# A change to a kernel

A Trainium2 kernel in raw Bass. Each change is traced through the code before it is run; then its result is given, and at the end why.

## The inputs

From the reference program:

~~~python
kernel_name = 'mk_macaron_d1_jaxref_r8_b9f0d4'
~~~

The reference program's inputs, by name, type and shape:

~~~text
L0_attn_x: float32 [4, 512, 128]
L0_attn_Wq: float32 [128, 128]
L0_attn_Wv: float32 [128, 128]
L0_attn_Wo: float32 [128, 128]
L0_attn_Wg: float32 [128, 128]
L0_attn_beta: float32 [16]
L0_attn_ln_gamma: float32 [128]
L0_attn_ln_beta: float32 [128]
L0_ffn_w_router: float32 [128, 8]
L0_ffn_w1: float32 [8, 128, 512]
L0_ffn_b1: float32 [8, 512]
L0_ffn_w2: float32 [8, 512, 128]
L0_ffn_b2: float32 [8, 128]
~~~

## The kernel

This version passes the check below. Lines that stand in the diff are not repeated here, as marked.

~~~python
from contextlib import ExitStack
import concourse.bass as bass
from concourse import mybir
ALU = mybir.AluOpType
ACT = mybir.ActivationFunctionType
AX_X = mybir.AxisListType.X
F32 = mybir.dt.float32
F16 = mybir.dt.float16
I32 = mybir.dt.int32
P = 128
H = 128
T = 2048
NT = T // P
SEQ = 512
NG = T // SEQ
TG = SEQ // P
E = 8
F = 512
FC = F // P
NJ = NT + E - 1
# ... lines 21 to 28 stand in the diff
    with ExitStack() as ctx:
        def sb(name, shape, dt=F32):
            return ctx.enter_context(nc.sbuf_tensor(name, shape, dt))
        def bank(name):
            return ctx.enter_context(nc.psum_tensor(name, [P, 512], F32))
        def sem(name):
# ... lines 35 to 44 stand in the diff
        XN = sb("XN", [P, NT, H])
        XNT = sb("XNT", [P, NG, SEQ])
        W1 = sb("W1", [P, E, W1C])
        W2 = sb("W2", [P, E, FC * H])
        B2 = sb("B2", [P, E, H])
        AW = sb("AW", [P, A_END])
        CST = sb("CST", [P, C_END])
        ident = CST[:, C_ID:C_ID + P]
        bns = sb("bns", [P, TG, 6])
        mv = sb("mv", [P, NT, 2])
# ... lines 55 to 95 stand in the diff
        decay_t = sb("decay_t", [P, 1])
        decay = sb("decay", [P, 1])
        decay_row = sb("decay_row", [P, SEQ])
        gb_half = sb("gb_half", [P, 2])
        state = sb("state", [P, 2, SEQ])
        yq = sb("yq", [P, 2, SEQ])
        th = sb("th", [P, 2, SEQ])
        gate2 = sb("gate2", [P, 2, SEQ])
        sq = sb("sq", [P, 2, SEQ])
        dg = sb("dg", [P, 2, SEQ])
        bg = sb("bg", [P, 2, SEQ])
        vary = sb("vary", [P, 2, TG])
        rstd_y = sb("rstd_y", [P, 2, TG])
        psT = [bank("psT0"), bank("psT1")]
        psH = [bank("psH0"), bank("psH1")]
        psY = [bank("psY0"), bank("psY1")]
        psR = bank("psR")
        psX = bank("psX")
        psV, psQ, psG, psD = psH[0], psH[1], psY[0], psY[1]
        x_in = sems("x_in", NG)
        w1_in, w2_in, b2_in, aw_in, cst_in = sem("w1_in"), sem("w2_in"), sem("b2_in"), sem("aw_in"), sem("cst_in")
        order = sem("order")
        nh_set = sem("nh_set")
        var_sb, rstd_sb, xn_sb = sems("var_sb", 3), sems("rstd_sb", 3), sems("xn_sb", 3)
        xt_ps, xt_sb = sems("xt_ps", 3), sems("xt_sb", 3)
# ... lines 121 to 126 stand in the diff
        xg_ps, xg_sb, w1_sb, h_ps = sems("xg_ps", 2), sems("xg_sb", 2), sems("w1_sb", 2), sems("h_ps", 2)
        h_sb, y_ps, y_sb = sems("h_sb", 2), sems("y_ps", 2), sems("y_sb", 2)
        dt_sb, decay_sb = sem("dt_sb"), sem("decay_sb")
        v_ps, q_ps, g_ps, scan_sb, yq_sb = sem("v_ps"), sem("q_ps"), sem("g_ps"), sem("scan_sb"), sem("yq_sb")
        d_ps, th_sb, gate_sb, sq_sb, dg_sb, bg_sb = (sem("d_ps"), sem("th_sb"), sem("gate_sb"), sem("sq_sb"),
                                                     sem("dg_sb"), sem("bg_sb"))
        vy_ps, o_ps, vy_sb, ry_sb, x2_sb = sem("vy_ps"), sem("o_ps"), sem("vy_sb"), sem("ry_sb"), sem("x2_sb")
        fin_sb, done = sem("fin_sb"), sem("done")
        def ring_count(j, r):
            return (j - r) * (16 // RING) + 16
        def ring_total(r):
            return 16 * len(range(r, NJ, RING))
        block = ctx.enter_context(nc.Block())
        @block.sync
        def _(sp):
            for g in range(NG):
                sp.dma_start(X[:, g * TG:(g + 1) * TG, :], x_rows[:, g * TG:(g + 1) * TG, :]).then_inc(x_in[g], 16)
                if g == 0:
                    sp.dma_start(CST[:, :], const).then_inc(cst_in, 16)
                    sp.dma_start(AW[:, :], attn).then_inc(aw_in, 16)
# ... lines 147 to 166 stand in the diff
            sp.wait_ge(done, 16 * NG)
        @block.gpsimd
        def _(pool):
            nc.gpsimd.memset(neg_half[:, :], -0.5).then_inc(nh_set, 1)
            pool.wait_ge(nh_set, 1)
# ... lines 172 to 215 stand in the diff
                act.wait_ge(xt_ps[n], g + 1)
                nc.scalar.copy(XNT[:, g, :], psT[g % 2][:, :]).then_inc(xt_sb[n], 1)
# ... lines 218 to 235 stand in the diff
            def square(b):
                act.wait_ge(d_ps, b + 1)
                nc.scalar.activation(sq[:, b % 2, :], psD[:, :], ACT.Square).then_inc(sq_sb, 1)
            def beta_gate(b):
                act.wait_ge(gate_sb, b + 1)
                nc.scalar.activation(bg[:, b % 2, :], gate2[:, b % 2, :], ACT.Copy,
                                     scale=gb_half[:, 1:2]).then_inc(bg_sb, 1)
            act.wait_ge(aw_in, 16)
            nc.scalar.activation(decay_t[:, :], AW[:, A_DECAY:A_DECAY + 1], ACT.Tanh, scale=0.5).then_inc(dt_sb, 1)
            for g in range(NG):
                evacuate(0, g)
# ... lines 247 to 282 stand in the diff
                pe.wait_ge(cnt_sb[k], 1)
# ... lines 284 to 289 stand in the diff
                                            start=(t == 0), stop=(t == NT - 1))
                last.then_inc(row_ps[k], 1)
# ... lines 292 to 302 stand in the diff
                    pe.wait_ge(y_sb[k], j - 1)
                e = pe.value_load(expert_of_tile[0:1, bass.ds(j, 1)], min_val=0, max_val=E - 1)
                for c in range(FC):
                    pe.wait_ge(h_sb[k], j * FC + (c + 1))
                    last = nc.tensor.matmul(psY[u][:, 0:H], hid[:, u, c * P:(c + 1) * P],
                                            W2[:, bass.ds(e, 1), c * H:(c + 1) * H].rearrange("p e n -> p (e n)"),
                                            start=(c == 0), stop=(c == FC - 1))
                last.then_inc(y_ps[k], 1)
            def ffn(k):
                pe.wait_ge(exp_sb[k], 1)
                turn(k, 0, 0)
                turn(k, 1, 1)
# ... lines 315 to 321 stand in the diff
                end = (NJ - 2) - (NJ - 2) % RING
                with pe.Fori(1, end // RING) as q:
                    for r in range(RING):
# ... lines 325 to 331 stand in the diff
                pe.wait_ge(xt_sb[1], b + 1)
                for bank_, col, sem_, free in ((psV, A_V, v_ps, scan_sb), (psQ, A_Q, q_ps, yq_sb),
                                               (psG, A_G, g_ps, gate_sb)):
                    if b:
                        pe.wait_ge(free, b)
                    nc.tensor.matmul(bank_[:, :], AW[:, col:col + H], XNT[:, b, :],
                                     start=True, stop=True).then_inc(sem_, 1)
            def centre(b):
                pe.wait_ge(yq_sb, b + 1)
                if b:
                    pe.wait_ge(dg_sb, b)
                nc.tensor.matmul(psD[:, :], CST[:, C_CENTER:C_CENTER + P], yq[:, b % 2, :],
# ... lines 344 to 349 stand in the diff
                last.then_inc(vy_ps, 1)
                if b:
                    pe.wait_ge(x2_sb, b)
                pe.wait_ge(dg_sb, b + 1)
                for i in range(TG):
                    nc.tensor.matmul(psR[:, i * P:(i + 1) * P], dg[:, b % 2, i * P:(i + 1) * P],
                                     AW[:, A_O:A_O + H], start=True, stop=True)
                pe.wait_ge(bg_sb, b + 1)
                for i in range(TG):
                    last = nc.tensor.matmul(psX[:, i * P:(i + 1) * P], bg[:, b % 2, i * P:(i + 1) * P],
                                            AW[:, A_O:A_O + H], start=True, stop=True)
# ... lines 361 to 392 stand in the diff
        def _(dve):
            steps = [0]
            def step(ins):
                steps[0] += 1
                ins.then_inc(order, 1)
                dve.wait_ge(order, steps[0])
            def over(ap, n):
                return ap.unsqueeze(2).broadcast_to([ap.shape[0], ap.shape[1], n])
            def rows(ap, n):
                return ap.unsqueeze(1).broadcast_to([ap.shape[0], n, ap.shape[1]])
            v = nc.vector
            def ln_stats(n, g):
                for i in range(TG):
                    last = v.bn_stats(bns[:, i, :], X[:, g * TG + i, :])
                step(last)
# ... lines 408 to 413 stand in the diff
                dve.wait_ge(rstd_sb[n], g + 1)
                for t in range(g * TG, (g + 1) * TG):
# ... lines 416 to 476 stand in the diff
                    dve.wait_ge(y_out[k][r], ring_count(j, r) - 16)
                dve.wait_ge(y_ps[k], j + 1)
                v.tensor_tensor(ys[:, r, :], psY[r % 2][:, 0:H],
# ... lines 480 to 504 stand in the diff
                return last
            def ffn_then_stats(b):
                step(add_ffn(0, b))
                ln_stats(1, b)
            def attend(b):
                u = b % 2
                dve.wait_ge(v_ps, b + 1)
                v.tensor_tensor_scan(state[:, u, :], decay_row[:, :], psV[:, :], 0.0,
                                     ALU.mult, ALU.add).then_inc(scan_sb, 1)
                dve.wait_ge(scan_sb, b + 1)
                dve.wait_ge(q_ps, b + 1)
                v.tensor_tensor(yq[:, u, :], psQ[:, :], state[:, u, :], ALU.mult).then_inc(yq_sb, 1)
                dve.wait_ge(th_sb, b + 1)
                v.scalar_tensor_tensor(gate2[:, u, :], th[:, u, :], 1.0, psG[:, :], ALU.add,
                                       ALU.mult).then_inc(gate_sb, 1)
                dve.wait_ge(gate_sb, b + 1)
                dve.wait_ge(d_ps, b + 1)
                dve.wait_ge(sq_sb, b + 1)
                v.scalar_tensor_tensor(dg[:, u, :], psD[:, :], gb_half[:, 0:1], gate2[:, u, :], ALU.mult,
                                       ALU.mult).then_inc(dg_sb, 1)
            def var_y(b):
                dve.wait_ge(vy_ps, b + 1)
                v.tensor_scalar(vary[:, b % 2, :], psT[b % 2][:, 0:TG], 1.0 / H, EPS, ALU.mult,
                                ALU.add).then_inc(vy_sb, 1)
            def add_attention(b):
                dve.wait_ge(o_ps, b + 1)
                dve.wait_ge(ry_sb, b + 1)
                for i in range(TG):
                    t = b * TG + i
                    last = v.scalar_tensor_tensor(X[:, t, :], psR[:, i * P:(i + 1) * P], rstd_y[:, b % 2, i:i + 1],
                                                  X[:, t, :], ALU.mult, ALU.add)
                step(last)
                chunk = X[:, b * TG:(b + 1) * TG, :].rearrange("p t h -> p (t h)")
# ... lines 538 to 556 stand in the diff
            ffn(0)
# ... lines 558 to 585 stand in the diff
                add_ffn(1, g).then_inc(fin_sb, 1)
def kernel(**inputs):
    import numpy as np
    import concourse.bacc as bacc
    from concourse.bass_utils import run_bass_kernel_spmd
    a = {n: np.asarray(v) for n, v in inputs.items()}
    w1 = a["L0_ffn_w1"].transpose(1, 0, 2)
    b1 = a["L0_ffn_b1"].reshape(E, FC, P).transpose(2, 0, 1)
    w2 = a["L0_ffn_w2"].reshape(E, FC, P, H).transpose(2, 0, 1, 3)
    attn = np.concatenate([a["L0_attn_Wq"].T, a["L0_attn_Wv"].T, a["L0_attn_Wg"].T, a["L0_attn_Wo"].T,
                           a["L0_attn_ln_gamma"][:, None], a["L0_attn_ln_beta"][:, None],
                           np.repeat(a["L0_attn_beta"], H // a["L0_attn_beta"].shape[0])[:, None],
                           a["L0_ffn_w_router"]], axis=1)
    const = np.zeros((P, C_END), np.float32)
    const[:, C_ID:C_ID + P] = np.eye(P)
    const[:, C_TRI:C_TRI + P] = np.triu(np.ones((P, P)), 1)
    const[:, C_ONE:C_ONE + P] = 1.0
    const[:, C_CENTER:C_CENTER + P] = np.eye(P) - 1.0 / H
# ... lines 604 to 610 stand in the diff
        "w2": np.ascontiguousarray(w2.reshape(P, E * F)),
        "b2": np.ascontiguousarray(a["L0_ffn_b2"].reshape(E * H)),
        "attn": np.ascontiguousarray(attn),
        "const": const,
    }
    nc = bacc.Bacc("TRN2", target_bir_lowering=False, num_devices=1)
    args = [nc.dram_tensor(n, v.shape, mybir.dt.from_np(v.dtype), kind="ExternalInput").ap()
            for n, v in arrays.items()]
    out = nc.dram_tensor("out", (T, H), F32, kind="ExternalOutput").ap()
    program(nc, *args, out)
    r = run_bass_kernel_spmd(nc, [arrays], core_ids=[0])
    return r.results[0]["out"].reshape(a["L0_attn_x"].shape)
~~~

## The check

Each version is built for the chip and then run in the instruction-level simulator with its race detector on. The run must end, and the outputs must be finite and agree with the reference within bounds. A version can fail by a data race, a semaphore race, a deadlock, NaN or inf, wrong values, a read of memory that it has not written, or a refusal by the build. The simulator fills memory that was never written with NaN and refuses most reads of bytes that still belong to an earlier tile.

## Change 1, to the kernel above

~~~diff
--- before.py
+++ after.py
@@ -21,8 +21,10 @@
 RING = 4
 W1C = F + FC
 EPS = 1e-5
+ROUND = 1.5 * 2.0 ** 23
 C_ID, C_TRI, C_ONE, C_CENTER, C_IOTA, C_DEC, C_MASK, C_TOK = 0, 128, 256, 384, 512, 640, 648, 776
-C_END = C_TOK + NT
+C_LANE = C_TOK + NT
+C_END = C_LANE + 1
 A_Q, A_V, A_G, A_O, A_GAMMA, A_BETA, A_DECAY, A_ROUTER = 0, 128, 256, 384, 512, 513, 514, 515
 A_END = A_ROUTER + E
 def program(nc, x, w1, w2, b2, attn, const, out):
@@ -35,10 +37,10 @@
             return ctx.enter_context(nc.semaphore(name))
         def sems(name, n):
             return [sem(f"{name}{i}") for i in range(n)]
-        xn_dram = nc.dram_tensor("xn_rows", [T, H], F32, kind="Internal").ap()
-        y_dram = nc.dram_tensor("y_slots", [NJ * P, H], F32, kind="Internal").ap()
-        xn_rows = xn_dram.rearrange("(p t) h -> p t h", t=NT)
-        y_rows = y_dram.rearrange("(j p) h -> p j h", p=P)
+        xn_dram = nc.dram_tensor("xn_rows", [T + P, H], F32, kind="Internal").ap()
+        y_dram = nc.dram_tensor("y_rows", [T + P, H], F32, kind="Internal").ap()
+        xn_rows = xn_dram[0:T, :].rearrange("(p t) h -> p t h", t=NT)
+        y_rows = y_dram[0:T, :].rearrange("(p t) h -> p t h", t=NT)
         x_rows = x.rearrange("(t p) h -> p t h", p=P)
         out_rows = out.rearrange("(t p) h -> p t h", p=P)
         X = sb("X", [P, NT, H])
@@ -55,41 +57,41 @@
         vare = sb("vare", [P, NT])
         rstd = sb("rstd", [P, NT])
         neg_half = sb("neg_half", [P, TG])
+        nmr = sb("nmr", [P, NT])
+        nmean = sb("nmean", [P, NT])
+        iota16 = sb("iota16", [P, P], F16)
+        tok_i = sb("tok_i", [P, NT], I32)
+        logits = sb("logits", [P, NT, E])
         rmax = sb("rmax", [P, NT])
         z = sb("z", [P, NT, E])
         ez = sb("ez", [P, NT, E])
         ssum = sb("ssum", [P, NT])
-        rsum = sb("rsum", [P, NT])
-        prob = sb("prob", [P, NT, E])
-        pmax = sb("pmax", [P, NT])
+        prob = sb("prob", [P, NT])
         half_w = sb("half_w", [P, NT])
         key = sb("key", [P, NT, E])
         kmax = sb("kmax", [P, NT])
         oh = sb("oh", [P, E, NT])
         cnt = sb("cnt", [P, E])
         run = sb("run", [P, E, NT])
-        tot_i = sb("tot_i", [P, E], I32)
-        tiles_i = sb("tiles_i", [P, E], I32)
-        tiles_f = sb("tiles_f", [P, E])
-        end_t = sb("end_t", [P, E])
-        base_t = sb("base_t", [P, E])
-        base_s = sb("base_s", [P, E])
+        part = sb("part", [P, 2 * E, NT])
+        tiles_r = sb("tiles_r", [P, E])
+        tiles = sb("tiles", [P, 1 + E])
+        ends = sb("ends", [P, 1 + E])
+        base = sb("base", [P, E])
         slot_f = sb("slot_f", [P, NT])
         slot_i = sb("slot_i", [P, NT], I32)
         lane_i = sb("lane_i", [P, NT], I32)
         tile_i = sb("tile_i", [P, NT], I32)
-        lane_f = sb("lane_f", [P, NT])
-        tile_f = sb("tile_f", [P, NT])
         lane_oh = sb("lane_oh", [P, NT, P], F16)
-        tile_oh = sb("tile_oh", [P, NT, NJ])
         tile_tok = sb("tile_tok", [P, NT, NJ], F16)
+        unused = sb("unused", [P, NJ])
         row_of_slot = sb("row_of_slot", [P, NJ], I32)
         past = sb("past", [P, NJ, E])
         exp_f = sb("exp_f", [P, NJ])
         expert_of_tile = sb("expert_of_tile", [P, NJ], I32)
         xg = sb("xg", [P, RING, H])
-        xgt = sb("xgt", [P, 2, P])
-        w1c = sb("w1c", [P, 2, W1C])
+        xgt = sb("xgt", [P, RING, P])
+        w1c = sb("w1c", [P, RING, W1C])
         hid = sb("hid", [P, 2, F])
         ys = sb("ys", [P, RING, H])
         yt = sb("yt", [P, NT, H])
@@ -121,6 +123,8 @@
         logit_ps, z_sb, ez_sb, cnt_sb = sems("logit_ps", 2), sems("z_sb", 2), sems("ez_sb", 2), sems("cnt_sb", 2)
         pref_ps, hot_sb, row_ps, row_sb = sems("pref_ps", 2), sems("hot_sb", 2), sems("row_ps", 2), sems("row_sb", 2)
         exp_sb, xn_out = sems("exp_sb", 2), sems("xn_out", 2)
+        logit_sb, slot_sb, tile_sb = sems("logit_sb", 2), sems("slot_sb", 2), sems("tile_sb", 2)
+        pow_sb, spare_out, tok_sb = sem("pow_sb"), sem("spare_out"), sem("tok_sb")
         xg_in = [sems(f"xg_in{k}_", RING) for k in range(2)]
         y_out = [sems(f"y_out{k}_", RING) for k in range(2)]
         yt_in = [sems(f"yt_in{k}_", NG) for k in range(2)]
@@ -147,20 +151,18 @@
             sp.dma_start(W1[:, :, :].rearrange("p e n -> p (e n)"), w1).then_inc(w1_in, 16)
             sp.dma_start(W2[:, :, :].rearrange("p e n -> p (e n)"), w2).then_inc(w2_in, 16)
             sp.dma_start(B2[:, :, :].rearrange("p e n -> p (e n)"), b2.partition_broadcast(P)).then_inc(b2_in, 16)
+            sp.wait_ge(cst_in, 16)
+            sp.dma_start(xn_dram[T:T + P, :], ident).then_inc(spare_out, 16)
             for k in range(2):
                 for g in range(NG):
                     sp.wait_ge(xn_sb[2 * k], g + 1)
                     sp.dma_start(xn_rows[:, g * TG:(g + 1) * TG, :],
                                  XN[:, g * TG:(g + 1) * TG, :]).then_inc(xn_out[k], 16)
-                def store(j, r):
-                    sp.wait_ge(y_sb[k], j + 1)
-                    sp.dma_start(y_rows[:, bass.ds(j, 1), :].rearrange("p j h -> p (j h)"),
-                                 ys[:, r, :]).then_inc(y_out[k][r], 16)
-                with sp.Fori(0, NJ // RING) as q:
-                    for r in range(RING):
-                        store(q * RING + r, r)
-                for j in range(NJ - NJ % RING, NJ):
-                    store(j, j % RING)
+                for r in range(RING):
+                    sp.wait_ge(y_out[k][r], ring_total(r))
+                for g in range(NG):
+                    sp.dma_start(yt[:, g * TG:(g + 1) * TG, :],
+                                 y_rows[:, g * TG:(g + 1) * TG, :]).then_inc(yt_in[k][g], 16)
             for g in range(NG):
                 sp.wait_ge(fin_sb, g + 1)
                 sp.dma_start(out_rows[:, g * TG:(g + 1) * TG, :], X[:, g * TG:(g + 1) * TG, :]).then_inc(done, 16)
@@ -172,44 +174,49 @@
             def rsqrt_x(n, g):
                 c = slice(g * TG, (g + 1) * TG)
                 pool.wait_ge(var_sb[n], g + 1)
-                nc.gpsimd.tensor_tensor(rstd[:, c], vare[:, c], neg_half[:, :], ALU.pow).then_inc(rstd_sb[n], 1)
+                nc.gpsimd.tensor_tensor(rstd[:, c], vare[:, c], neg_half[:, :], ALU.pow).then_inc(pow_sb, 1)
+                pool.wait_ge(pow_sb, n * NG + g + 1)
+                nc.gpsimd.tensor_tensor(nmr[:, c], nmean[:, c], rstd[:, c], ALU.mult).then_inc(rstd_sb[n], 1)
             def rsqrt_y(b):
                 pool.wait_ge(vy_sb, b + 1)
                 nc.gpsimd.tensor_tensor(rstd_y[:, b % 2, :], vary[:, b % 2, :], neg_half[:, :],
                                         ALU.pow).then_inc(ry_sb, 1)
-            def gather_slots(k):
+            def tile_hots(k):
+                pool.wait_ge(slot_sb[k], 1)
+                for t in range(NT):
+                    last = nc.gpsimd.tensor_scalar(tile_tok[:, t, :], iota16[:, 0:NJ], tile_i[:, t:t + 1],
+                                                   tok_i[:, t:t + 1], ALU.is_equal, ALU.mult)
+                last.then_inc(tile_sb[k], 1)
+            def ffn(k):
                 pool.wait_ge(row_sb[k], 1)
                 pool.wait_ge(xn_out[k], 16 * NG)
-                for j in range(NJ):
+                def gather(j):
                     if j >= RING:
                         pool.wait_ge(xg_ps[k], j - RING + 1)
                     pool.indirect_dma_start(out=xg[:, j % RING, :], out_offset=None, in_=xn_dram,
                                             in_offset=bass.IndirectOffsetOnAxis(ap=row_of_slot[:, j:j + 1], axis=0)
                                             ).then_inc(xg_in[k][j % RING], 16)
-            def all_stored(k):
-                for r in range(RING):
-                    pool.wait_ge(y_out[k][r], ring_total(r))
-            def gather_tokens(k, g):
-                for t in range(g * TG, (g + 1) * TG):
-                    pool.indirect_dma_start(out=yt[:, t, :], out_offset=None, in_=y_dram,
-                                            in_offset=bass.IndirectOffsetOnAxis(ap=slot_i[:, t:t + 1], axis=0)
-                                            ).then_inc(yt_in[k][g], 16)
+                for j in range(RING):
+                    gather(j)
+                for j in range(NJ):
+                    pool.wait_ge(y_sb[k], j + 1)
+                    pool.indirect_dma_start(out=y_dram, in_=ys[:, j % RING, :], in_offset=None,
+                                            out_offset=bass.IndirectOffsetOnAxis(ap=row_of_slot[:, j:j + 1], axis=0)
+                                            ).then_inc(y_out[k][j % RING], 16)
+                    if j + RING < NJ:
+                        gather(j + RING)
             for g in range(NG):
                 rsqrt_x(0, g)
-            gather_slots(0)
-            all_stored(0)
-            gather_tokens(0, 0)
-            for g in range(1, NG):
-                gather_tokens(0, g)
-                rsqrt_x(1, g - 1)
-            rsqrt_x(1, NG - 1)
+            tile_hots(0)
+            pool.wait_ge(spare_out, 16)
+            ffn(0)
+            for g in range(NG):
+                rsqrt_x(1, g)
             for b in range(NG):
                 rsqrt_y(b)
                 rsqrt_x(2, b)
-            gather_slots(1)
-            all_stored(1)
-            for g in range(NG):
-                gather_tokens(1, g)
+            tile_hots(1)
+            ffn(1)
         @block.scalar
         def _(act):
             def evacuate(n, g):
@@ -218,18 +225,25 @@
             def softmax_exp(k):
                 act.wait_ge(z_sb[k], 1)
                 nc.scalar.activation(ez[:, :, :], z[:, :, :], ACT.Exp).then_inc(ez_sb[k], 1)
-            def hidden(k, j, u):
+            def normalise(n, g):
+                act.wait_ge(rstd_sb[n], g + 1)
+                for t in range(g * TG, (g + 1) * TG):
+                    last = nc.scalar.activation(XN[:, t, :], X[:, t, :], ACT.Identity, scale=rstd[:, t:t + 1],
+                                                bias=nmr[:, t:t + 1])
+                last.then_inc(xn_sb[n], 1)
+            def hidden(k, j, r):
+                u = r % 2
                 act.wait_ge(h_ps[k], j + 1)
                 act.wait_ge(w1_sb[k], j + 1)
                 for c in range(FC):
                     nc.scalar.activation(hid[:, u, c * P:(c + 1) * P], psH[u][:, c * P:(c + 1) * P], ACT.Relu,
-                                         bias=w1c[:, u, F + c:F + c + 1]).then_inc(h_sb[k], 1)
+                                         bias=w1c[:, r, F + c:F + c + 1]).then_inc(h_sb[k], 1)
             def ffn(k):
-                with act.Fori(0, NJ // 2) as q:
-                    for u in range(2):
-                        hidden(k, q * 2 + u, u)
-                for j in range(NJ - NJ % 2, NJ):
-                    hidden(k, j, j % 2)
+                with act.Fori(0, NJ // RING) as q:
+                    for r in range(RING):
+                        hidden(k, q * RING + r, r)
+                for j in range(NJ - NJ % RING, NJ):
+                    hidden(k, j, j % RING)
             def tanh_gate(b):
                 act.wait_ge(g_ps, b + 1)
                 nc.scalar.activation(th[:, b % 2, :], psG[:, :], ACT.Tanh, scale=0.5).then_inc(th_sb, 1)
@@ -247,36 +261,49 @@
             softmax_exp(0)
             ffn(0)
             act.wait_ge(decay_sb, 1)
+            normalise(1, 0)
             evacuate(1, 0)
+            normalise(1, 1)
             tanh_gate(0)
             evacuate(1, 1)
-            for b in range(NG):
-                square(b)
-                beta_gate(b)
-                if b + 1 < NG:
-                    tanh_gate(b + 1)
-                if b + 2 < NG:
-                    evacuate(1, b + 2)
-                if b == NG - 2:
-                    evacuate(2, 0)
-            for g in range(1, NG):
-                evacuate(2, g)
+            square(0)
+            beta_gate(0)
+            normalise(1, 2)
+            tanh_gate(1)
+            evacuate(1, 2)
+            normalise(1, 3)
+            square(1)
+            beta_gate(1)
+            tanh_gate(2)
+            evacuate(1, 3)
+            normalise(2, 0)
+            square(2)
+            beta_gate(2)
+            evacuate(2, 0)
+            tanh_gate(3)
+            normalise(2, 1)
+            square(3)
+            beta_gate(3)
+            evacuate(2, 1)
+            normalise(2, 2)
+            evacuate(2, 2)
+            normalise(2, 3)
+            evacuate(2, 3)
             softmax_exp(1)
             ffn(1)
         @block.tensor
         def _(pe):
-            def transpose_x(n, g):
+            def transpose_x(n, g, bank_read=None):
                 pe.wait_ge(xn_sb[n], g + 1)
-                if g >= 2:
-                    pe.wait_ge(xt_sb[n], g - 1)
+                if bank_read:
+                    pe.wait_ge(*bank_read)
                 for i in range(TG):
                     last = nc.tensor.transpose(psT[g % 2][:, i * P:(i + 1) * P], XN[:, g * TG + i, :], ident)
                 last.then_inc(xt_ps[n], 1)
             def route(k, g):
                 pe.wait_ge(xt_sb[2 * k], g + 1)
                 for i in range(TG):
-                    t = g * TG + i
-                    last = nc.tensor.matmul(psR[:, t * E:(t + 1) * E], XNT[:, g, i * P:(i + 1) * P],
+                    last = nc.tensor.matmul(psT[g % 2][:, i * E:(i + 1) * E], XNT[:, g, i * P:(i + 1) * P],
                                             AW[:, A_ROUTER:A_ROUTER + E], start=True, stop=True)
                 last.then_inc(logit_ps[k], 1)
             def slot_table(k):
@@ -284,6 +311,7 @@
                 nc.tensor.matmul(psX[:, 0:E], CST[:, C_TRI:C_TRI + P], cnt[:, :], start=True, stop=True)
                 nc.tensor.matmul(psX[:, E:2 * E], CST[:, C_ONE:C_ONE + P], cnt[:, :],
                                  start=True, stop=True).then_inc(pref_ps[k], 1)
+                pe.wait_ge(tile_sb[k], 1)
                 pe.wait_ge(hot_sb[k], 1)
                 for t in range(NT):
                     last = nc.tensor.matmul(psX[:, 2 * E:2 * E + NJ], lane_oh[:, t, :], tile_tok[:, t, :],
@@ -292,11 +320,13 @@
             def turn(k, j, r):
                 pe.wait_ge(xg_in[k][r], ring_count(j, r))
                 nc.tensor.transpose(psT[r % 2][:, 0:P], xg[:, r, :], ident).then_inc(xg_ps[k], 1)
-            def up(k, j, u):
+            def up(k, j, r):
+                u = r % 2
+                pe.wait_ge(w1_sb[k], j + 1)
                 pe.wait_ge(xg_sb[k], j + 1)
                 for c in range(FC):
-                    last = nc.tensor.matmul(psH[u][:, c * P:(c + 1) * P], w1c[:, u, c * P:(c + 1) * P],
-                                            xgt[:, u, :], start=True, stop=True)
+                    last = nc.tensor.matmul(psH[u][:, c * P:(c + 1) * P], w1c[:, r, c * P:(c + 1) * P],
+                                            xgt[:, r, :], start=True, stop=True)
                 last.then_inc(h_ps[k], 1)
             def down(k, j, u, reused):
                 if reused:
@@ -315,7 +345,7 @@
                 up(k, 0, 0)
                 def steady(s, r, reused):
                     turn(k, s + 2, (r + 2) % RING)
-                    up(k, s + 1, (r + 1) % 2)
+                    up(k, s + 1, (r + 1) % RING)
                     down(k, s, r % 2, reused)
                 for s in range(RING):
                     steady(s, s, s >= 2)
@@ -325,7 +355,7 @@
                         steady(q * RING + r, r, True)
                 for s in range(end, NJ - 2):
                     steady(s, s % RING, True)
-                up(k, NJ - 1, (NJ - 1) % 2)
+                up(k, NJ - 1, (NJ - 1) % RING)
                 down(k, NJ - 2, (NJ - 2) % 2, True)
                 down(k, NJ - 1, (NJ - 1) % 2, True)
             def project(b):
@@ -344,6 +374,8 @@
                                  start=True, stop=True).then_inc(d_ps, 1)
             def project_out(b):
                 pe.wait_ge(sq_sb, b + 1)
+                if b >= 2:
+                    pe.wait_ge(logit_sb[1], b - 1)
                 for i in range(TG):
                     last = nc.tensor.matmul(psT[b % 2][:, i:i + 1], sq[:, b % 2, i * P:(i + 1) * P],
                                             CST[:, C_ONE:C_ONE + 1], start=True, stop=True)
@@ -361,32 +393,39 @@
                 last.then_inc(o_ps, 1)
             pe.wait_ge(cst_in, 16)
             pe.wait_ge(aw_in, 16)
-            for g in range(NG):
-                transpose_x(0, g)
+            transpose_x(0, 0)
+            transpose_x(0, 1)
+            for g in range(NG):
                 route(0, g)
+                if g + 2 < NG:
+                    transpose_x(0, g + 2, (logit_sb[0], g + 1))
             slot_table(0)
             pe.wait_ge(w2_in, 16)
             ffn(0)
             transpose_x(1, 0)
             project(0)
             transpose_x(1, 1)
-            for b in range(NG):
-                centre(b)
-                if b + 1 < NG:
-                    project(b + 1)
-                project_out(b)
-                if b + 2 < NG:
-                    pe.wait_ge(vy_sb, b + 1)
-                    transpose_x(1, b + 2)
-                if b == NG - 2:
-                    pe.wait_ge(vy_sb, b + 1)
-                    transpose_x(2, 0)
-            pe.wait_ge(vy_sb, NG)
-            for g in range(1, NG):
-                transpose_x(2, g)
-            pe.wait_ge(x2_sb, NG)
-            for g in range(NG):
-                route(1, g)
+            centre(0)
+            project(1)
+            project_out(0)
+            transpose_x(1, 2, (vy_sb, 1))
+            centre(1)
+            project(2)
+            project_out(1)
+            transpose_x(1, 3, (vy_sb, 2))
+            centre(2)
+            transpose_x(2, 0)
+            project(3)
+            route(1, 0)
+            project_out(2)
+            centre(3)
+            transpose_x(2, 1)
+            route(1, 1)
+            project_out(3)
+            transpose_x(2, 2, (vy_sb, 3))
+            route(1, 2)
+            transpose_x(2, 3, (vy_sb, 4))
+            route(1, 3)
             slot_table(1)
             ffn(1)
         @block.vector
@@ -408,6 +447,7 @@
                 for i in range(TG):
                     last = v.bn_aggr(mv[:, g * TG + i, :], bns[:, i, :])
                 step(last)
+                v.tensor_scalar(nmean[:, g * TG:(g + 1) * TG], mv[:, g * TG:(g + 1) * TG, 0], -1.0, None, ALU.mult)
                 v.tensor_scalar(vare[:, g * TG:(g + 1) * TG], mv[:, g * TG:(g + 1) * TG, 1], EPS, None,
                                 ALU.add).then_inc(var_sb[n], 1)
             def ln_apply(n, g):
@@ -416,61 +456,61 @@
                     last = v.tensor_scalar(XN[:, t, :], X[:, t, :], mv[:, t, 0:1], rstd[:, t:t + 1],
                                            ALU.subtract, ALU.mult)
                 last.then_inc(xn_sb[n], 1)
+            def keep_logits(k, g):
+                dve.wait_ge(logit_ps[k], g + 1)
+                v.tensor_copy(logits[:, g * TG:(g + 1) * TG, :].rearrange("p t e -> p (t e)"),
+                              psT[g % 2][:, 0:TG * E]).then_inc(logit_sb[k], 1)
             def routing(k):
-                dve.wait_ge(logit_ps[k], NG)
-                logits = psR[:, 0:NT * E].rearrange("p (t e) -> p t e", e=E)
-                step(v.tensor_reduce(rmax[:, :], logits, AX_X, ALU.max))
-                v.tensor_tensor(z[:, :, :], logits, over(rmax[:, :], E), ALU.subtract).then_inc(z_sb[k], 1)
-                dve.wait_ge(ez_sb[k], 1)
-                step(v.tensor_reduce(ssum[:, :], ez[:, :, :], AX_X, ALU.add))
-                step(v.reciprocal(rsum[:, :], ssum[:, :]))
-                step(v.tensor_tensor(prob[:, :, :], ez[:, :, :], over(rsum[:, :], E), ALU.mult))
-                step(v.tensor_reduce(pmax[:, :], prob[:, :, :], AX_X, ALU.max))
-                v.tensor_scalar(half_w[:, :], pmax[:, :], 0.5, None, ALU.mult)
-                step(v.tensor_tensor(key[:, :, :], prob[:, :, :], over(pmax[:, :], E), ALU.is_equal))
-                step(v.tensor_tensor(key[:, :, :], key[:, :, :], rows(CST[:, C_DEC:C_DEC + E], NT), ALU.mult))
+                dve.wait_ge(logit_sb[k], NG)
+                step(v.tensor_reduce(rmax[:, :], logits[:, :, :], AX_X, ALU.max))
+                v.tensor_tensor(z[:, :, :], logits[:, :, :], over(rmax[:, :], E), ALU.subtract).then_inc(z_sb[k], 1)
+                dve.wait_ge(z_sb[k], 1)
+                step(v.scalar_tensor_tensor(key[:, :, :], z[:, :, :], 0.0, rows(CST[:, C_DEC:C_DEC + E], NT),
+                                            ALU.is_equal, ALU.mult))
                 step(v.tensor_reduce(kmax[:, :], key[:, :, :], AX_X, ALU.max))
                 step(v.tensor_tensor(oh[:, :, :].rearrange("p e t -> p t e"), key[:, :, :], over(kmax[:, :], E),
                                      ALU.is_equal))
                 v.tensor_reduce(cnt[:, :], oh[:, :, :], AX_X, ALU.add).then_inc(cnt_sb[k], 1)
                 step(v.tensor_tensor_scan(run[:, :, :].rearrange("p e t -> p (e t)"), CST[:, C_MASK:C_MASK + NT * E],
                                           oh[:, :, :].rearrange("p e t -> p (e t)"), 0.0, ALU.mult, ALU.add))
+                v.tensor_tensor(part[:, 0:E, :], run[:, :, :], oh[:, :, :], ALU.mult)
                 dve.wait_ge(pref_ps[k], 1)
-                step(v.tensor_scalar(tot_i[:, :], psX[:, E:2 * E], float(P - 1), None, ALU.add))
-                step(v.tensor_scalar(tiles_i[:, :], tot_i[:, :], 7, None, ALU.logical_shift_right))
-                step(v.tensor_copy(tiles_f[:, :], tiles_i[:, :]))
-                step(v.tensor_tensor_scan(end_t[:, :], CST[:, C_ONE:C_ONE + E], tiles_f[:, :], 0.0,
+                step(v.tensor_scalar(tiles_r[:, :], psX[:, E:2 * E], 0.5 * P - 0.5, 1.0 / P, ALU.add, ALU.mult))
+                step(v.tensor_scalar(tiles[:, 1:1 + E], tiles_r[:, :], ROUND, ROUND, ALU.add, ALU.subtract))
+                step(v.tensor_tensor_scan(ends[:, :], CST[:, C_ONE:C_ONE + 1 + E], tiles[:, :], -1.0 / P,
                                           ALU.mult, ALU.add))
-                step(v.tensor_tensor(base_t[:, :], end_t[:, :], tiles_f[:, :], ALU.subtract))
-                step(v.scalar_tensor_tensor(base_s[:, :], base_t[:, :], float(P), psX[:, 0:E], ALU.mult, ALU.add))
-                step(v.tensor_tensor(run[:, :, :], run[:, :, :], over(base_s[:, :], NT), ALU.add))
-                step(v.tensor_tensor(run[:, :, :], run[:, :, :], oh[:, :, :], ALU.mult))
-                step(v.tensor_reduce(slot_f[:, :], run[:, :, :].rearrange("p e t -> p t e"), AX_X, ALU.add))
-                step(v.tensor_scalar(slot_i[:, :], slot_f[:, :], -1.0, None, ALU.add))
-                v.tensor_scalar(lane_i[:, :], slot_i[:, :], P - 1, None, ALU.bitwise_and)
-                step(v.tensor_scalar(tile_i[:, :], slot_i[:, :], 7, None, ALU.logical_shift_right))
-                v.tensor_copy(lane_f[:, :], lane_i[:, :])
-                step(v.tensor_copy(tile_f[:, :], tile_i[:, :]))
-                v.tensor_tensor(lane_oh[:, :, :], rows(CST[:, C_IOTA:C_IOTA + P], NT), over(lane_f[:, :], P),
-                                ALU.is_equal)
-                step(v.tensor_tensor(tile_oh[:, :, :], rows(CST[:, C_IOTA:C_IOTA + NJ], NT), over(tile_f[:, :], NJ),
-                                     ALU.is_equal))
-                v.tensor_tensor(tile_tok[:, :, :], tile_oh[:, :, :], over(CST[:, C_TOK:C_TOK + NT], NJ),
-                                ALU.mult).then_inc(hot_sb[k], 1)
-                step(v.tensor_tensor(past[:, :, :], rows(end_t[:, :], NJ), over(CST[:, C_IOTA:C_IOTA + NJ], E),
+                step(v.scalar_tensor_tensor(base[:, :], ends[:, 0:E], float(P), psX[:, 0:E], ALU.mult, ALU.add))
+                step(v.tensor_tensor(part[:, E:2 * E, :], oh[:, :, :], over(base[:, :], NT), ALU.mult))
+                step(v.tensor_reduce(slot_f[:, :], part[:, :, :].rearrange("p e t -> p t e"), AX_X, ALU.add))
+                step(v.tensor_copy(slot_i[:, :], slot_f[:, :]))
+                v.tensor_scalar(tile_i[:, :], slot_i[:, :], 7, None,
+                                ALU.logical_shift_right).then_inc(slot_sb[k], 1)
+                step(v.tensor_scalar(lane_i[:, :], slot_i[:, :], P - 1, None, ALU.bitwise_and))
+                for t in range(NT):
+                    last = v.tensor_scalar(lane_oh[:, t, :], iota16[:, :], lane_i[:, t:t + 1], None, ALU.is_equal)
+                last.then_inc(hot_sb[k], 1)
+                step(v.tensor_tensor(past[:, :, :], rows(ends[:, 1:1 + E], NJ), over(CST[:, C_IOTA:C_IOTA + NJ], E),
                                      ALU.is_le))
                 step(v.tensor_reduce(exp_f[:, :], past[:, :, :], AX_X, ALU.add))
                 v.tensor_scalar(expert_of_tile[:, :], exp_f[:, :], float(E - 1), None, ALU.min).then_inc(exp_sb[k], 1)
                 dve.wait_ge(row_ps[k], 1)
-                v.tensor_copy(row_of_slot[:, :], psX[:, 2 * E:2 * E + NJ]).then_inc(row_sb[k], 1)
+                step(v.tensor_scalar(unused[:, :], psX[:, 2 * E:2 * E + NJ], 0.0, CST[:, C_LANE:C_LANE + 1],
+                                     ALU.is_equal, ALU.mult))
+                v.scalar_tensor_tensor(row_of_slot[:, :], psX[:, 2 * E:2 * E + NJ], float(T), unused[:, :],
+                                       ALU.add, ALU.add).then_inc(row_sb[k], 1)
+                dve.wait_ge(ez_sb[k], 1)
+                step(v.tensor_reduce(ssum[:, :], ez[:, :, :], AX_X, ALU.add))
+                step(v.reciprocal(prob[:, :], ssum[:, :]))
+                step(v.tensor_scalar(half_w[:, :], prob[:, :], 0.5, None, ALU.mult))
             def expert(j):
                 return dve.value_load(expert_of_tile[0:1, bass.ds(j, 1)], min_val=0, max_val=E - 1)
-            def fetch(k, j, u):
+            def fetch_w1(k, j, r):
                 e = expert(j)
-                v.tensor_copy(w1c[:, u, :], W1[:, bass.ds(e, 1), :].rearrange("p e n -> p (e n)")
+                v.tensor_copy(w1c[:, r, :], W1[:, bass.ds(e, 1), :].rearrange("p e n -> p (e n)")
                               ).then_inc(w1_sb[k], 1)
+            def fetch_x(k, j, r):
                 dve.wait_ge(xg_ps[k], j + 1)
-                v.tensor_copy(xgt[:, u, :], psT[u][:, 0:P]).then_inc(xg_sb[k], 1)
+                v.tensor_copy(xgt[:, r, :], psT[r % 2][:, 0:P]).then_inc(xg_sb[k], 1)
             def finish(k, j, r, reused):
                 e = expert(j)
                 if reused:
@@ -480,25 +520,35 @@
                                 B2[:, bass.ds(e, 1), :].rearrange("p e n -> p (e n)"), ALU.add).then_inc(y_sb[k], 1)
             def ffn(k):
                 dve.wait_ge(exp_sb[k], 1)
-                fetch(k, 0, 0)
-                fetch(k, 1, 1)
+                for j in range(3):
+                    fetch_w1(k, j, j)
+                fetch_x(k, 0, 0)
+                fetch_x(k, 1, 1)
                 def steady(s, r, reused):
-                    dve.wait_ge(h_ps[k], s + 1)
-                    dve.wait_ge(h_sb[k], FC * s + FC)
-                    fetch(k, s + 2, r % 2)
+                    fetch_x(k, s + 2, (r + 2) % RING)
+                    if reused:
+                        dve.wait_ge(h_ps[k], s)
+                        dve.wait_ge(h_sb[k], FC * s)
+                    fetch_w1(k, s + 3, (r + 3) % RING)
                     finish(k, s, r, reused)
                 for s in range(RING):
+                    if s:
+                        dve.wait_ge(h_ps[k], s)
+                        dve.wait_ge(h_sb[k], FC * s)
                     steady(s, s, False)
-                end = (NJ - 2) - (NJ - 2) % RING
+                end = (NJ - 3) - (NJ - 3) % RING
                 with dve.Fori(1, end // RING) as q:
                     for r in range(RING):
                         steady(q * RING + r, r, True)
-                for s in range(end, NJ - 2):
-                    steady(s, s % RING, True)
-                for s in range(NJ - 2, NJ):
+                for s in range(end, NJ):
+                    if s + 3 < NJ:
+                        steady(s, s % RING, True)
+                        continue
+                    if s + 2 < NJ:
+                        fetch_x(k, s + 2, (s + 2) % RING)
                     finish(k, s, s % RING, True)
             def add_ffn(k, g):
-                dve.wait_ge(yt_in[k][g], 16 * TG)
+                dve.wait_ge(yt_in[k][g], 16)
                 for t in range(g * TG, (g + 1) * TG):
                     last = v.scalar_tensor_tensor(X[:, t, :], yt[:, t, :], half_w[:, t:t + 1], X[:, t, :],
                                                   ALU.mult, ALU.add)
@@ -538,19 +588,23 @@
                 v.tensor_tensor(chunk, chunk, psX[:, :], ALU.add).then_inc(x2_sb, 1)
                 dve.wait_ge(x2_sb, b + 1)
                 ln_stats(2, b)
-            dve.wait_ge(x_in[0], 16)
-            ln_stats(0, 0)
-            for g in range(1, NG):
+            v.memset(tiles[:, 0:1], 0.0)
+            for g in range(NG):
                 dve.wait_ge(x_in[g], 16)
                 ln_stats(0, g)
-                ln_apply(0, g - 1)
+                if g:
+                    ln_apply(0, g - 1)
             ln_apply(0, NG - 1)
+            dve.wait_ge(cst_in, 16)
+            v.tensor_copy(iota16[:, :], CST[:, C_IOTA:C_IOTA + P])
+            v.tensor_copy(tok_i[:, :], CST[:, C_TOK:C_TOK + NT])
             dve.wait_ge(dt_sb, 1)
             v.tensor_scalar(decay[:, :], decay_t[:, :], 0.5, 0.5, ALU.mult, ALU.add)
             v.memset(decay_row[:, :], 1.0)
             step(v.tensor_scalar(gb_half[:, :], AW[:, A_GAMMA:A_GAMMA + 2], 0.5, None, ALU.mult))
             v.tensor_scalar(decay_row[:, :], decay_row[:, :], decay[:, 0:1], None, ALU.mult).then_inc(decay_sb, 1)
-            dve.wait_ge(cst_in, 16)
+            for g in range(NG):
+                keep_logits(0, g)
             routing(0)
             dve.wait_ge(w1_in, 16)
             dve.wait_ge(b2_in, 16)
@@ -558,28 +612,24 @@
             dve.wait_ge(decay_sb, 1)
             ffn_then_stats(0)
             ffn_then_stats(1)
-            ln_apply(1, 0)
             ffn_then_stats(2)
-            ln_apply(1, 1)
             attend(0)
             ffn_then_stats(3)
-            ln_apply(1, 2)
             var_y(0)
             attend(1)
-            ln_apply(1, 3)
             add_attention(0)
             var_y(1)
             attend(2)
             add_attention(1)
-            ln_apply(2, 0)
+            keep_logits(1, 0)
             var_y(2)
             attend(3)
             add_attention(2)
+            keep_logits(1, 1)
             var_y(3)
-            ln_apply(2, 1)
             add_attention(3)
-            ln_apply(2, 2)
-            ln_apply(2, 3)
+            keep_logits(1, 2)
+            keep_logits(1, 3)
             routing(1)
             ffn(1)
             for g in range(NG):
@@ -604,7 +654,8 @@
     const[:, C_IOTA:C_IOTA + P] = np.arange(P)
     const[:, C_DEC:C_DEC + E] = E - np.arange(E)
     const[:, C_MASK:C_MASK + NT * E] = np.tile(np.arange(NT) > 0, E)
-    const[:, C_TOK:C_TOK + NT] = NT * np.arange(P)[:, None] + np.arange(NT)
+    const[:, C_TOK:C_TOK + NT] = NT * np.arange(P)[:, None] + np.arange(NT) - T
+    const[:, C_LANE] = np.arange(P)
     arrays = {
         "x": np.ascontiguousarray(a["L0_attn_x"].reshape(T, H)),
         "w1": np.ascontiguousarray(np.concatenate([w1, b1], axis=2).reshape(P, E * W1C)),
~~~

### Trace

1. The diff in order.
   - Constants: `ROUND`, `C_LANE`, and one more CST column.
   - DRAM: `xn_dram` and `y_dram` become T+P rows, and `y_rows` is indexed by token.
   - SBUF: new `nmr`, `nmean`, `iota16`, `tok_i`, `logits`, `part`, `tiles_r`, `tiles`, `ends`, `base`, `unused`. `xgt` and `w1c` go from 2 to RING slots.
   - Semaphores: `logit_sb`, `slot_sb`, `tile_sb`, `pow_sb`, `spare_out`, `tok_sb` added.
   - SP: writes spare rows, drops the y stores, loads `yt`.
   - Pool: computes `nmr` and `tile_tok`, gathers, and now scatters to `y_dram`.
   - ACT: `normalise`, new order.
   - PE: logits move from psR to psT, new order.
   - DVE: routing arithmetic, split fetch, new order.
   - Host: token ids less T, lane column.

2. Routing arithmetic. `tiles_r=(tot+63.5)/128`, then +ROUND−ROUND. tot=0 gives 0.496→0, 1 gives 0.504→1, 128 gives 1.496→1, 129 gives 1.504→2. The scan starts at −1/128 with `tiles[:,0]=0` (memset at the head of DVE), so `ends[0]=-1/128` and base = 128·tiles−1+prefix. Adding the inclusive `run` gives the zero-based slot. `past`: cum−1/128 ≤ j holds exactly when cum ≤ j. Values agree.

3. Top expert. `z==0` times CST_DEC gives positive keys only at maxima, and `kmax` picks the first. The top probability is exp(0)/ssum, so `reciprocal(ssum)` serves. `ez_sb` is awaited before ssum. Closed.

4. Slot table. Tokens become −2048..−1, exact in fp16 and never 0, so `psX==0` marks an empty slot. Its row is T+lane; used slots get their token. Each token row is written once, and `y_rows` "(p t)" matches NT·p+t. The VectorE may read int32 `[P,1]` scalars, and the two in `tile_hots` share a dtype; for GpSimd the Trainium skill does not say. `unused` and `row_of_slot` each take one PSUM input. `iota16` and `tok_i` are written by DVE well before `slot_sb`.

5. Is psX overwritten while read? PE waits `hot_sb`, incremented after DVE's `base` read of psX, which is stepped. `tile_sb` covers `tile_tok`. Closed.

6. FFN rings on DVE. steady(s) does `fetch_x(s+2)` into slot (s+2)%4, last used by tile s−2; the previous trip waited h_ps ≥ s−1, so up(s−2) is done. For s=2 the loop waits h_ps ≥ 2 before slot 0. `fetch_w1(s+3)` reuses tile s−1's slot after h_ps ≥ s and h_sb ≥ 4s. A middle trip, s=9: w1 tile 12 enters slot 0 after tile 8 is finished. Tail: NJ=23, end=20; s=19 fetches w1 22, s=20 fetches x 22, and s=21, 22 only finish. PE turns 0..22; ACT runs 20 in the loop plus 3. Counts agree.

7. psT in the FFN: turn(s+2) follows up(s), which waited xg_sb ≥ s+1, so the copy of tile s has left the bank. Closed by `pe.wait_ge(xg_sb[k], j + 1)`.

8. Can Pool's new order deadlock? gather(j+4) follows scatter(j), which needs finish(j). turn(s+2) needs gather(s+2), issued after scatter(s−2), whose down precedes on PE. There is no cycle.

9. LayerNorm on ACT. `nmr` waits `pow_sb` n·NG+g+1, and Pool calls run 0:0..3, 1:0..3, 2:0..3, so the counts match. XN overwritten in normalise(1): Pool waited xn_out[0]=64 before giving rstd_sb[1]. X is changed by add_attention(b) only after o_ps, which descends from xn_sb[1]. normalise(2,g) follows evacuate(1,g), hence the transpose. Closed.

10. Attention order, by hand. PE: T10 P0 T11 C0 P1 O0 T12 C1 P2 O1 T13 C2 T20 P3 R0 O2 C3 T21 R1 O3 T22 R2 T23 R3. ACT's norm(2,0) needs add_attention(0), which DVE runs before attend(2). R0 needs evacuate(2,0), after beta_gate(2), supplied by attend(2). O2 needs logit_sb[1] ≥ 1 from keep_logits(1,0), ahead of var_y(2). attend(3) needs th(3) and C3, both free by then. O3 needs logit_sb ≥ 2, ahead of var_y(3). It drains.

11. Banks there. T20 writes psT0 after P2's wait on xt_sb[1] ≥ 3; T21 after P3's wait on ≥ 4. T22 waits vy_sb 3, T23 vy_sb 4. First phase: T(0,2) waits logit_sb[0] 1 and T(0,3) waits 2. No two engines meet in a bank.

12. DRAM across phases. The gather waits `xn_out` 64 and `spare_out` 16, so spare rows are written. SP reads `y_rows` after all `ring_total` values; second-phase scatters descend from `yt_in[0]`. `ys` reuse waits on `y_out` of tile j−4. Closed.

13. Are scatters ordered among themselves? Scatter j writes `y_dram` at `row_of_slot[:, j]`. Token rows are disjoint, but every empty slot at lane p names row T+p, in any tile. With 2048 tokens and 23 tiles there are 23·128−2048 = 896 empty slots over 128 spare rows, so rows repeat between DMAs. Within one DMA they are distinct. Before scatter j Pool waits only `y_sb[k] >= j+1`; finish(j) waited `y_out` for j−4. Thus j and j−4 are ordered, while j and j−1 are not. The y_sb increment for j does not descend from completion of scatter j−1.

14. Does the shared Pool queue order them? The Trainium skill's DMA page says two DMAs through the same queue are not ordered in their writes and that only the completion semaphore is. With 896 empties, trailing empty or partial tiles next to each other on a shared lane are hard to avoid: each expert's partial tile ends at lane 127. So two unordered writes reach the same DRAM bytes. The removed code stored to `[NJ * P, H]` rows, all disjoint. The data there is never read, so values do not suffer; only an access check would object.

15. Weighing. Arithmetic, rings, banks and the attention order close. The one open pair is the write-write overlap on spare rows T..T+127 of `y_dram`. If the detector resolves indirect DRAM writes by row or by whole tensor, it reports this in the first FFN. If it leaves them out, the run should pass. The forecast is a data race, with moderate doubt.

Verdict before the run: it fails with a data race (chance of passing: 45 in 100).

### Result

The version failed with a data race.

~~~text
RaceCondition: Single-core race (core 0)
WRITE(y_rows) without proper synchronization with prior op WRITE(y_rows) that updates y_out0_2 to 80, but this WRITE only waited on y_out0_2 >= 64. Both are SDMA packets (numbered per (queue, engine) ring, over the whole run, in the order their producers registered them): prior is packet #40 on SWDGE queue 0 (qPoolDynamic) engine 0; current is packet #42 on SWDGE queue 0 (qPoolDynamic) engine 0: same ring (engine 0), but no packet from #40 up to (not including) #42 carries DMB or WB, and a bit on the later packet itself orders nothing before it. Remedy: DMB or WB on the earlier packet (or one  [cut]
Prior Instruction I-303 :  PL DMACopy out=[dt.float32@y_rows_set:[[128, 2176], [1, 128]]] in=[dt.float32@ys_set+256:[[512, 128], [1, 128]], dt.int32@row_of_slot_set+18:[[23, 128], [1, 1]], R[Pool_last_index_301]] queue=qPoolDynamic mode=Copy oob_is_err=True cce_op=AluOpType.bypass single_packet=False ant_dge_precooked=False  update:S[y_out0_2]+=16
Current Instruction I-311 :  PL DMACopy out=[dt.float32@y_rows_set:[[128, 2176], [1, 128]]] in=[dt.float32@ys_set+384:[[512, 128], [1, 128]], dt.int32@row_of_slot_set+19:[[23, 128], [1, 1]], R[Pool_last_index_309]] queue=qPoolDynamic mode=Copy oob_is_err=True cce_op=AluOpType.bypass single_packet=False ant_dge_precooked=False  update:S[y_out0_3]+=16
~~~

## Trying a fix

Step 13 found this fault. I-303 is the scatter of tile 18, raising `y_out0_2` to 80, and I-311 that of tile 19. The 64 waited on comes from `finish(18)`, which covers tile 14. The message's remedy is cut; a completion wait between successive scatters is needed.

~~~diff
--- before.py
+++ after.py
@@ -201,4 +201,6 @@
                 for j in range(NJ):
                     pool.wait_ge(y_sb[k], j + 1)
+                    if j:
+                        pool.wait_ge(y_out[k][(j - 1) % RING], ring_count(j - 1, (j - 1) % RING))
                     pool.indirect_dma_start(out=y_dram, in_=ys[:, j % RING, :], in_offset=None,
                                             out_offset=bass.IndirectOffsetOnAxis(ap=row_of_slot[:, j:j + 1], axis=0)
~~~

Before tile 19 Pool now waits for `ring_count(18, 2)`, which is 80, so scatter 18 has landed in full. Each scatter waits for the one before, which orders distances two and three as well. The next increment of that semaphore is issued on Pool after the wait, and four gathers stay ahead, so no cycle arises. Space totals are unchanged. The risk is a second fault in the later attention order or the second FFN, which the first run never reached. Chance of passing: 77 in 100.

The patched version passed the check.

The run confirms that waiting for each scatter's completion before the next removes the race; the patched version was not run on a chip. The patch cures the fault but adds order: scatters sharing no row now wait too, and their overlap is lost, as is the early issue of `gather(j + RING)` behind them. The four gathers ahead count from the scatter waited on: before scatter j they are those of tiles j to j + 3, and tile j's own has already been used. Spare rows of its own for each tile would also separate the writes.

## Why change 1 failed

The rule comes from the Trainium skill's DMA page: one queue does not order the writes of two DMAs, and only a full completion count does. Before the change, `y_dram` had `[NJ * P, H]` rows, one for each slot, so no two tile stores of one FFN met and no wait between them was needed.

On a chip (not run), rows T to T+127 of `y_dram` are never read, since SP loads only `y_dram[0:T, :]`, and token rows are unique. By the code the race spoils no output, so only the checker objects.

The trace in hindsight. The forecast was right, and by the true cause. Step 13 decided it, and its count holds: 23·128 − 2048 = 896.

The open doubt in step 15 is settled as far as indirect writes being checked. The first report is tiles 18 and 19, not 0 and 1, so the detector likely follows real rows rather than the whole tensor. Why no earlier partial pair was named is not shown, and the token counts that might explain it are not printed. Step 4 left Pool's int32 scalar operands open; the patched version keeps those lines and passes the check.

To carry over. When a change turns disjoint DMA stores into an indirect scatter with dummy rows for padding, check whether two scatters in flight can name the same dummy row and whether a completion wait lies between them, even if the row is never read. The same holds for any two DMAs that write the same bytes.
